# A change to a kernel

A Trainium2 kernel in raw Bass. Each change is traced through the code before it is run; then its result is given, and at the end why.

## The inputs

From the reference program:

~~~python
kernel_name = 'mk_xattn_ffn_d1_seqx_r4_6fd068'
~~~

The reference program's inputs, by name, type and shape:

~~~text
x: float32 [16, 128, 1024]
ctx_4096: float32 [16, 128, 1024]
mask_1x1xSxS2_bk0: bool [1, 1, 128, 128]
L0_xattn_Wq: float32 [1024, 4096]
L0_xattn_Wk: float32 [1024, 1024]
L0_xattn_Wv: float32 [1024, 1024]
L0_xattn_Wo: float32 [4096, 1024]
L0_ffn_W_base: float32 [1024, 1024]
L0_ffn_b_base: float32 [1024]
L0_ffn_W_router: float32 [8, 1024]
L0_ffn_A: float32 [8, 16, 1024]
L0_ffn_B: float32 [8, 1024, 16]
~~~

## The kernel

This version passes the check below. Parts that the changes do not touch are left out, as marked.

~~~python
import concourse.bass as bass
from concourse import mybir
from contextlib import ExitStack
F32 = mybir.dt.float32
F32R = mybir.dt.float32r
U32 = mybir.dt.uint32
U8 = mybir.dt.uint8
I32 = mybir.dt.int32
ALU = mybir.AluOpType
ACT = mybir.ActivationFunctionType
AX = mybir.AxisListType
P = 128
D = 1024
KC = 8
C = 4
T = 512
G = 8
SCALE = 0.08838834764831845
CAP = 30.0
EPS = 1e-5
class Counter:
    def __init__(self, sem, step=1):
        self.sem, self.step, self.value = sem, step, 0
class Item:
    __slots__ = ("engine", "waits", "fn", "counter", "cost", "value", "left", "users", "due", "kb", "landing")
    def __init__(self, engine, waits, fn, counter, cost, kb):
        self.engine, self.waits, self.fn, self.counter = engine, waits, fn, counter
        self.cost, self.kb, self.value, self.left, self.users = cost, kb, None, 0, []
class Queues:
    COST = {"pe": 227, "act": 600, "dve": 640, "pool": 1000, "sp": 340, "flex": 640}
    ENGINES = ("pe", "act", "dve", "pool", "sp")
    SEEN, DMA_SEEN, DMA_NS_PER_KB, SLOW, BACKLOG = 90, 2100, 3.0, 2.2, 2
    def __init__(self):
        self.items, self.landing = [], self.DMA_SEEN
        self.order = {e: [] for e in self.ENGINES}
    def put(self, engine, waits, fn, counter=None, cost=None, kb=None):
        it = Item(engine, [m for m in waits if m is not None], fn, counter,
                  self.COST[engine] if cost is None else cost, kb)
        assert all(m.counter is not None for m in it.waits)
        it.landing = self.landing
        self.items.append(it)
        return it if counter is not None else None
    def arrange(self):
        pe = [i for i in self.items if i.engine == "pe"]
        ready = {e: [] for e in self.COST}
        for n, it in enumerate(self.items):
# ... lines 47 to 54 left out
        for it in pe:
            it.due = now
            now += it.cost
        for it in reversed(self.items):
# ... lines 59 to 64 left out
        def choose(e):
            mine = ready[e]
            if e == "dve":
                mine = mine + ready["flex"]
            elif e == "pool" and not mine and len(ready["dve"]) >= self.BACKLOG:
                mine = ready["flex"]
            if not mine:
                return None
            best = min(mine, key=lambda r: r[:2])
            ready["flex" if best[2].engine == "flex" else e].remove(best)
            return best[2]
# ... lines 76 to 108 left out
        while events:
# ... lines 110 to 115 left out
            else:
                for u in x.users:
                    u.left -= 1
                    if not u.left:
# ... lines 120 to 124 left out
                        else:
                            start(u.engine, now)
        assert sum(len(v) for v in self.order.values()) == len(self.items)
        for e in self.ENGINES:
            for it in self.order[e]:
# ... lines 130 to 134 left out
        for it in self.order[engine]:
# ... lines 136 to 140 left out
                    eng.wait_ge(c.sem, v)
                    seen[c] = v
            ins = it.fn(eng)
            if it.counter is not None:
                ins.then_inc(it.counter.sem, it.counter.step)
KB = 1024
RING = 4
WARM = 20
CROWDED = 3000
CHAIN = "pool"
NB = [0, 5, 2, 6, 4, 7, 3]
def program(nc, xT, xN, ctxT, gran, mask, bias, cst, dram, out):
    kD, vD, vE, qD, XcD, QSD, X2D, x1D, rD = dram
    ctx = ExitStack()
    with ctx:
        start_at = (nc.sbuf_base + 31) // 32 * 32
        top = [start_at]
        def at(name, shape, dt, offset):
            return nc.alloc_sbuf_tensor_at(name, shape, dt, offset=offset)
        def nbytes(shape, dt):
            n = 1 if dt == U8 else 4
            for s in shape[1:]:
                n *= s
            return (n + 31) // 32 * 32
        def sb(name, shape, dt):
            o = top[0]
            top[0] += nbytes(shape, dt)
            return at(name, shape, dt, o)
# ... lines 169 to 175 left out
        r16 = [sb(f"r16{i}", [P, 16], F32) for i in range(2)]
        L1 = sb("L1", [P, T], F32)
        L2 = sb("L2", [P, T], F32)
        d_at = top[0]
        Dt = [sb(f"D{i}", [P, T], F32) for i in range(2)]
        sh = at("sh", [P, T], F32R, d_at)
        sl = at("sl", [P, T], F32R, d_at + 2 * KB)
        big = top[0]
        assert big + 196 * KB <= nc.sbuf_usable_end, (big, nc.sbuf_usable_end)
        def here(name, shape, dt, kb):
            assert kb * KB + nbytes(shape, dt) <= 196 * KB, name
            return at(name, shape, dt, big + int(kb * KB))
# ... lines 188 to 196 left out
        kt = [here(f"kt{i}", [P, T], F32, 168 + 2 * i) for i in range(4)]
# ... lines 198 to 212 left out
        NQW = 6
# ... lines 214 to 223 left out
        Y = here("Y", [P, KC, T], F32, 80)
        qf = [here(f"qf{i}", [P, 4, T], F32, 96 + 8 * i) for i in range(2)]
        r_at = [120, 128, 144, 152]
        Rh = [here(f"Rh{i}", [P, 1024], F32R, r_at[i]) for i in range(RING)]
        Rl = [here(f"Rl{i}", [P, 1024], F32R, r_at[i] + 4) for i in range(RING)]
        RAW = 3
        raw = [here(f"raw{i}", [P, 1024], F32, (112, 116, 136)[i]) for i in range(RAW)]
        RB = here("RB", [P, 4, T], F32, 160)
        stg = [here(f"stg{i}", [P, 2, T], F32R, 168 + 4 * i) for i in range(2)]
        p_at = [140, 176, 180, 184, 188, 192, 28]
        NP = len(p_at)
        Ph = [here(f"Ph{i}", [P, T], F32R, p_at[i]) for i in range(NP)]
        Pl = [here(f"Pl{i}", [P, T], F32R, p_at[i] + 2) for i in range(NP)]
        Pf = [here(f"Pf{i}", [P, T], F32, p_at[i] + 2) for i in range(NP)]
        F2 = [here("F0", [P, KC, 2, T], F32R, 0), here("F1", [P, KC, 2, T], F32R, 80)]
        FY = [here("FY0", [P, KC, T], F32, 32), here("FY1", [P, KC, T], F32, 176)]
        Bth = here("Bth", [P, 1024], F32R, 48)
        Btl = here("Btl", [P, 1024], F32R, 52)
        hwh = here("hwh", [P, T], F32R, 56)
        hwl = here("hwl", [P, T], F32R, 58)
        hwh2 = here("hwh2", [P, T], F32R, 142)
        hwl2 = here("hwl2", [P, T], F32R, 192)
        FS = [here(f"FS{i}", [P, 4, 2, T], F32R, 64 + 96 * i) for i in range(2)]
        hs = here("hs", [P, T], F32, 60)
        lgT = here("lgT", [P, T], F32, 62)
        hw = here("hw", [P, T], F32, 192)
        wx = here("wx", [P, 4, P], F32, 194)
        lg = here("lg", [P, 4, 8], F32, 140.0)
        m8 = here("m8", [P, 4, 8], F32, 140.125)
        ix = here("ix", [P, 4, 8], U32, 140.25)
        ixf = here("ixf", [P, 4, 8], F32, 140.375)
        pr = here("pr", [P, 4, 4], F32, 140.5)
        oh = here("oh", [P, 2, 4, 8], F32, 140.75)
        wt = here("wt", [P, 4, 8], F32, 141.0)
        ps = [ctx.enter_context(nc.psum_tensor(f"ps{i}", [P, 512], F32)) for i in range(8)]
        counters = {}
        def cn(name, step=1):
            name = name if step > 1 else name.split("_")[0]
            if name not in counters:
                counters[name] = Counter(ctx.enter_context(nc.semaphore("s_" + name)), step)
            return counters[name]
        Q = Queues()
        put = Q.put
        def bc(ap, shape):
            return ap.to_broadcast(shape)
        def v4(ap):
            return ap.rearrange("p (b t) -> p b t", b=4)
        def f(ap):
            return ap.bitcast(F32)
        def dma(dst, src, waits, counter, kb, eng="sp"):
            return put(eng, waits, lambda e: e.dma_start(dst, src), cn(counter, 16), None, kb)
        def hi(dst, src, waits, name="hi", cost=None):
            return put("act", waits, lambda e: e.activation(dst, src, ACT.Copy), cn("act_" + name), cost)
        def tt(eng, dst, a, b, op, waits, name, cost=None):
            counter = {e: cn(e) for e in ("dve", "pool")} if eng == "flex" else cn(eng + "_" + name)
            return put(eng, waits, lambda e: e.tensor_tensor(dst, a, b, op), counter, cost)
        def lo(dst, src, hidst, waits, name="lo", eng="flex", cost=None):
            return tt(eng, dst, src, f(hidst), ALU.subtract, waits, name, cost)
        c_set = cn("dve_set")
        m_one = put("dve", [], lambda e: e.memset(f(ones[:, :]), 1.0), c_set)
# ... lines 284 to 287 left out
        def bank():
            b = next(i for i in ring_banks if bank_free[i] is not None)
            ring_banks.remove(b)
            ring_banks.append(b)
            waits, bank_free[b] = bank_free[b], None
            return b, waits
# ... lines 294 to 297 left out
        last_job = [None]
        def flush():
            while pending:
                pending.pop(0)()
        def step(job, evac, bg=1):
            for _ in range(bg):
                if background:
                    t = background.pop(0)
                    if t:
                        t()
            r = job()
            last_job[0] = r[1]
            flush()
            pending.append(lambda: evac(r))
        def three(pe_out, lh, ll, rh, rl, first, last, waits, mark=None, more=False):
            put("pe", waits, lambda e: e.matmul(pe_out, lh, rh, start=first, stop=False, skip_group_check=more))
            put("pe", [], lambda e: e.matmul(pe_out, lh, rl, start=False, stop=False, skip_group_check=more))
            return put("pe", [], lambda e: e.matmul(pe_out, ll, rh, start=False, stop=last, skip_group_check=more), mark)
# ... lines 316 to 330 left out
            def __init__(self, name, raws, highs, lows):
                self.name, self.raws, self.highs, self.lows = name, raws, highs, lows
                self.raw_free = [[] for _ in raws]
                self.free = [[] for _ in highs]
                self.n, self.turn, self.marks = 0, 0, {}
            def split(self, src, h, l, free):
                s = self.turn % len(self.raws)
                r = self.raws[s]
                d = dma(r[:, :], src, self.raw_free[s], f"d_{self.name}{s}", 512)
                a = hi(h, r[:, :], [d] + free, "wh", 1060)
                b = lo(l, r[:, :], h, [a] + free, "wl", "flex", 1200)
                self.turn += 1
                self.raw_free[s] = [a, b]
                return [a, b]
            def split2(self, src, h, l):
                s = self.turn % len(self.raws)
                r = self.raws[s]
                got = []
                for i in range(2):
                    x = slice(512 * i, 512 * i + 512)
                    d = dma(r[:, x], src[:, x], [], f"d_first{self.turn}{i}", 256)
                    a = hi(h[:, x], r[:, x], [d], "wh")
                    got.append([a, lo(l[:, x], r[:, x], h[:, x], [a], "wl")])
                self.turn += 1
                self.raw_free[s] = got[0] + got[1]
                return got
            def granule(self, src):
                w = self.n
                self.n += 1
                s = w % len(self.highs)
                free, self.free[s] = self.free[s], None
                self.marks[w] = self.split(src, self.highs[s][:, :], self.lows[s][:, :], free)
                return w
            def used(self, w, m):
                self.free[w % len(self.highs)] = [m]
            def tiles(self, w, k, width=P):
                o, s = k * width, w % len(self.highs)
                return self.highs[s][:, o:o + width], self.lows[s][:, o:o + width]
        GK, GV, GQ, GO, GB, GA, GBT, GR = 0, 8, 16, 48, 80, 88, 89, 90
        KW = Weights("kraw", kraw, kRh, kRl)
# ... lines 371 to 373 left out
        def ctx_part(W, c, buf, j):
            h, l = bufs[buf]
            m = W.split(ctxT[c, j], h[:, 2 * j:2 * j + 2, :].rearrange("p a t -> p (a t)"),
                        l[:, 2 * j:2 * j + 2, :].rearrange("p a t -> p (a t)"), buf_free[buf])
            buf_marks[buf] = buf_marks[buf][0:2 * j] + [m, m]
        def ctx_load(c, buf, W, parts=range(4)):
            for j in parts:
                ctx_part(W, c, buf, j)
        def k_job(w, buf, last):
            def job():
                b, waits = bank()
                bh, bl = bufs[buf]
                for k in range(KC):
                    lh, ll = KW.tiles(w, k)
                    m = three(ps[b][:, :], lh, ll, bh[:, k, :], bl[:, k, :], k == 0, k == KC - 1,
                              (KW.marks[w] + waits if k == 0 else []) + buf_marks[buf][k],
                              cn("pe_job") if k == KC - 1 else None)
                if last:
                    KW.used(w, m)
                return b, m
            return job
        def k_both():
            got = [bank() for _ in k_first]
            for k in range(KC):
                for w, (b, waits) in enumerate(got):
                    lh, ll = KW.tiles(w, k)
                    m = three(ps[b][:, :], lh, ll, cX[0][:, k, :], cX[1][:, k, :], k == 0, k == KC - 1,
                              (KW.marks[w] + waits if k == 0 else late[w] if k == 4 else []) + buf_marks["X"][k],
                              cn("pe_job") if k == KC - 1 else None)
                    got[w] = b, m if k == KC - 1 else waits
            last_job[0] = m
            return got
        kt_free, kst_free, kst_n = [[], []], [[], []], [0]
        k_store = {}
        def rotate(a, b, tmp, waits, free, name):
            c4, s4 = (bc(x.unsqueeze(1), [P, 4, P]) for x in (cosT, sinT))
            x = tt("dve", v4(tmp[1][:, :]), v4(a), s4, ALU.mult, waits + free, name)
            y = tt("dve", v4(tmp[0][:, :]), v4(b), s4, ALU.mult, waits + free, name)
            x2 = tt("dve", v4(a), v4(a), c4, ALU.mult, waits + [x], name)
            y2 = tt("dve", v4(b), v4(b), c4, ALU.mult, waits + [y], name)
            return [tt("dve", tmp[0][:, :], a, tmp[0][:, :], ALU.subtract, [x2, y], name),
                    tt("dve", tmp[1][:, :], b, tmp[1][:, :], ALU.add, [y2, x], name)]
        def k_evac(c, j, first):
            def go(r):
                (b0, m0), (b1, m1) = first[0], r
                n = j % 2
                got = rotate(ps[b0][:, :], ps[b1][:, :], kt[2 * n:2 * n + 2], [m0, m1, d_c], kt_free[n], "rope")
                bank_free[b0], bank_free[b1] = [got[0]], [got[1]]
                kt_free[n] = []
                for s in range(2):
                    src, z = kt[2 * n + s], kst_n[0] % 2
                    kst_n[0] += 1
                    h = hi(kst[z][:, 0, :], src[:, :], [got[s]] + kst_free[z], "kh")
                    l = lo(kst[z][:, 1, :], src[:, :], kst[z][:, 0, :], [h] + kst_free[z], "kl")
                    kt_free[n] += [h, l]
                    d = dma(kD[c, s, :, 2 * j:2 * j + 2].rearrange("l h p t -> (h p) l t"), f(kst[z][:, :, :]), [h, l],
                            f"d_ks{z}", 512)
                    kst_free[z] = [d]
                    k_store.setdefault(c, []).append(d)
            return go
        vst_free, vst_n, v_store = [[], []], [0], {}
        def v_job(W, w, buf, b4, last):
            def job():
                b, waits = bank()
                bh, bl = bufs[buf]
                for k in range(KC):
                    rh, rl = W.tiles(w + k // 2, k % 2, width=T)
                    xs = slice(b4 * P, b4 * P + P)
                    m = three(ps[b][:, :], bh[:, k, xs], bl[:, k, xs], rh, rl, k == 0, k == KC - 1,
                              (waits if k == 0 else []) + W.marks[w + k // 2] + buf_marks[buf][k],
                              cn("pe_job") if k % 2 else None)
                    if k % 2 and last and b4 == 3:
                        W.used(w + k // 2, m)
                return b, m
            return job
        def v_evac(c, half, b4, vst=vst, vst_free=vst_free, vst_n=vst_n, eng="sp"):
            def go(r):
                b, m = r
                n = vst_n[0] % 2
                vst_n[0] += 1
                h = hi(vst[n][:, 0, :], ps[b][:, :], [m] + vst_free[n], "v")
                l = lo(vst[n][:, 1, :], ps[b][:, :], vst[n][:, 0, :], [h] + vst_free[n], "v", "dve")
                bank_free[b] = [h, l]
                d = [dma(vE[x, b4][:, T * half:T * half + T], f(vst[n][:, x, :]), [h, l], f"d_vs{eng}{n}{x}", 256, eng)
                     for x in range(2)] if c == C - 1 else [
                     dma(vD[4 * half:4 * half + 4, c, x, :, b4, :].rearrange("g t d -> t g d"), f(v4(vst[n][:, x, :])),
                         [h, l], f"d_vs{eng}{n}{x}", 256, eng) for x in range(2)]
                vst_free[n] = d
                v_store.setdefault((c, half), []).extend(d)
# ... lines 463 to 478 left out
            def small(eng, waits, fn, name):
                return put(eng, waits, fn, cn(name), 250)
# ... lines 481 to 497 left out
            def first():
                for i in range(2):
                    s = 2 * (c % 2) + i
                    a = tt("dve", v4(Tt[s][:, :]), bc(ident.unsqueeze(1), [P, 4, P]), bc(mv[:, c, :, i:i + 1], [P, 4, P]),
                           ALU.mult, [st_done[c], d_c] + tt_free[s], "dg")
                    h = hi(Tr[s + 4][:, :], Tt[s][:, :], [a] + tt_free[s + 4], "dg")
                    diag[i] = [h, lo(Tr[s][:, :], Tt[s][:, :], Tr[s + 4][:, :], [h], "dg")]
            def second(i):
                def go():
                    s = 2 * (c % 2) + i
                    b, w = bank()
                    put("pe", diag[i] + [m_one] + w, lambda e: e.matmul(ps[b][:, :], ones[:, :], Tr[s + 4][:, :], start=True, stop=False))
                    m = put("pe", [], lambda e: e.matmul(ps[b][:, :], ones[:, :], Tr[s][:, :], start=False, stop=True), cn("pe_ln"))
                    tt_free[s] = tt_free[s + 4] = [m]
                    dst = xl[c % 2][i]
                    x = put("act", [m] + xl_free[c % 2], lambda e: e.activation(
                        dst[:, :], ps[b][:, :], ACT.Copy, scale=1.0 if i else -1.0), cn("act_ln"))
                    bank_free[b] = [x]
                    spread_m[c, i] = x
# ... lines 517 to 520 left out
        def x_blocks(cp):
# ... lines 522 to 537 left out
            def store(n, k, src, waits, kb, key):
                d = dma(XcD[cp, n, :, k], src, waits, f"d_xs{key}", kb)
                Xc_store.setdefault((cp, n), []).append(d)
                return d
# ... lines 542 to 615 left out
        SRC = [("raw", 0), ("S", 1), ("raw", 1), ("S", 2), ("S", 0), ("raw", 2), ("S", 3)]
# ... lines 617 to 628 left out
        def x_load(cp):
            got = []
            for n in range(7):
                d = [dma(f(Xq[n][:, 2 * k:2 * k + 2, 1, :]), XcD[cp, n, :, 2 * k:2 * k + 2],
                         x_free[n] + Xc_store[cp, n], f"d_xq{n}{k}", 512) for k in range(2)]
                got.append([])
                for k in range(4):
                    a, b = Xq[n][:, k, 0, :], Xq[n][:, k, 1, :]
                    h = hi(a, f(b), [d[k // 2]] + x_free[n], "xqh")
                    got[-1].append([h, lo(b, f(b), a, [h], "xql")])
            return got
        qs_store = {}
        def quad_weights(j, n):
            F, S = qraw[n % 2], Sq[n % 2]
# ... lines 643 to 676 left out
        def q_quad(cp, j, n, x_marks):
# ... lines 678 to 681 left out
            sums = {}
            def product(i, dst, first, waits):
                s, wm, kept = next(weights)
                for k in range(4):
                    lh, ll = qW[s][:, 0, k * P:k * P + P], qW[s][:, 1, k * P:k * P + P]
                    m = three(dst, lh, ll, Xq[i][:, k, 0, :], Xq[i][:, k, 1, :], first and k == 0, k == 3,
                              (wm + waits if k == 0 else []) + x_marks[i][k],
                              cn("pe_q") if k == 3 else None, not first)
                qW_free[s] = [m] + kept
                x_free[i] = [m]
                return m
# ... lines 693 to 750 left out
        OW = Weights("oraw", raw, Rh, Rl)
# ... lines 752 to 765 left out
        def att_load_qk(gi):
            c, g = groups[gi]
            n = gi % 2
            f_marks[gi] = [dma(qf[n][s:P:2, :, :], qD[c, g, s].rearrange("h p t -> p h t"),
                               att_in["f"][n] + q_store[c, g], f"d_qf{n}{s}", 512) for s in range(2)]
            k_marks[gi] = [dma(f(kT[n][s:P:2, :, :]), kD[c, s, :, g].rearrange("l p t -> p l t"),
                               att_in["k"][n] + k_store[c], f"d_kt{n}{s}", 256) for s in range(2)]
        def att_load_v(gi):
            c, g = groups[gi]
            n = gi % 2
            if c == C - 1:
                v_marks[gi] = [dma(f(vT[n][:, x, :, :]), vE[x, :, :, g * P:g * P + P].rearrange("b t d -> t b d"),
                                   att_in["v"][n] + v_store[c, g // 4], f"d_ve{n}{x}", 256) for x in range(2)]
                return
            v_marks[gi] = [dma(f(vT[n][:, :, :, :]).rearrange("p l b d -> p l (b d)"), vD[g, c].rearrange("l t b d -> t l (b d)"),
                               att_in["v"][n] + v_store[c, g // 4], f"d_vt{n}", 512)]
# ... lines 782 to 825 left out
        def att_rows(gi, b):
            i, st = gi % 2, rd_marks[gi]
            rb_marks[gi] = [dma(RB[:, x, :], bc(rD[i, x:x + 1, :], [P, T]), [st] + rb_free[x], f"d_rb{x}", 256, CHAIN) for x in range(4)]
            rd_free[i] = rb_marks[gi]
# ... lines 830 to 849 left out
            def job():
                b, waits = bank()
                s = w % RING
                for h in range(4):
                    o = h * 256 + (n % 2) * P
                    m = three(ps[b][:, :], Rh[s][:, o:o + P], Rl[s][:, o:o + P], Ah[:, 4 * par + h, :], Al[:, 4 * par + h, :],
                              h == 0, h == 3, waits + OW.marks[w] + a_marks[gi] if h == 0 else [], cn("pe_job") if h == 3 else None)
                if n % 2:
                    OW.used(w, m)
                a_war[par] = [m]
                return b, m
            return job
        y_marks, y_acc, x1_store, x_sum = {}, {}, {}, {}
        def y_load(c, j):
            y_marks[c, j] = dma(Y[:, 2 * j:2 * j + 2, :], xT[c][:, 2 * j:2 * j + 2, :], y_free[j], f"d_y{j}", 512)
        ln_free, ln_done = [list(xl_free[0] + xl_free[1])], list(xl_free[0] + xl_free[1])
        d_free = [list(ln_done), list(ln_done)]
        def o_evac(c, g, n):
            def go(r):
                b, m = r
                y = Y[:, n, :]
                if (c, g) == (0, 0):
                    a = put("act", [m] + y_free[n // 2], lambda e: e.activation(y, ps[b][:, :], ACT.Copy), cn("act_o"))
                    bank_free[b] = [a]
                    y_acc[c, n] = [tt("flex", y, y, Y2[:, n, :], ALU.add, [a, y_marks[c, n // 2]], "y")]
                    y2_free.append(y_acc[c, n][0])
                    return
                a = put("dve", [m, y_marks[c, n // 2]] + y_acc.get((c, n), []),
                        lambda e: e.tensor_tensor(y, ps[b][:, :], y, ALU.add), cn("dve_y"))
                bank_free[b] = [a]
                y_acc[c, n] = [a]
                if g == G - 1 and n:
                    x_sum[c] = tt("flex", L2[:, :], Y[:, 0, :] if n == 1 else L2[:, :], y, ALU.add,
                                  y_acc[c, 0] + ln_done + [a] if n == 1 else [x_sum[c], a], "ln")
                if g == G - 1 and n % 2:
                    j = n // 2
                    x1_store[c, j] = dma(x1D[c][:, 2 * j:2 * j + 2, :], Y[:, 2 * j:2 * j + 2, :],
                                         y_acc[c, n - 1] + y_acc[c, n], f"d_x1{j}", 512, CHAIN)
                    y_free[j] = [x1_store[c, j], x_sum[c]]
                    if c < C - 1:
                        y_load(c + 1, j)
            return go
        X2_store = {}
        def ln2(c, n1=6, n2=16):
            st = {}
            y = Y2
            def load():
                d = [dma(Y2[:, 2 * j:2 * j + 2, :], x1D[c][:, 2 * j:2 * j + 2, :], y2_free + [x1_store[c, j]], f"d_y2{j}", 512)
                     for j in range(4)]
                st["y"] = [d[k // 2] for k in range(KC)]
                split([x_sum[c]])
            def split(waits):
                a = hi(sh[:, :], L2[:, :], waits + d_free[0], "lnh")
                st["m"] = [a, lo(sl[:, :], L2[:, :], sh[:, :], [a] + d_free[1], "lnl")]
            def ones_mm():
                b, w = bank()
                put("pe", st["m"] + w + [m_one], lambda e: e.matmul(ps[b][:, :], ones[:, :], sh[:, :], start=True, stop=False))
                m = put("pe", [], lambda e: e.matmul(ps[b][:, :], ones[:, :], sl[:, :], start=False, stop=True), cn("pe_ln"))
                ln_free[0] = d_free[0] = d_free[1] = [m]
                return b, m
            def mean():
                b, m = ones_mm()
                st["negm"] = negm = put("act", [m] + ln_done, lambda e: e.activation(
                    L1[:, :], ps[b][:, :], ACT.Copy, scale=-1.0 / D), cn("act_ln"))
                bank_free[b] = [negm]
                acc, st["x"] = None, []
                for k in range(KC):
                    n = k % 2
                    a = tt("flex", y[:, k, :], y[:, k, :], L1[:, :], ALU.add, [negm, st["y"][k]], "ln")
                    st["x"].append(a)
                    if k == 0:
                        acc = put("act", [a] + ln_free[0], lambda e: e.activation(L2[:, :], y[:, 0, :], ACT.Square), cn("act_ln"))
                    else:
                        s = put("act", [a] + d_free[n], lambda e, k=k, n=n: e.activation(Dt[n][:, :], y[:, k, :], ACT.Square), cn("act_ln"))
                        acc = tt("flex", L2[:, :], L2[:, :], Dt[n][:, :], ALU.add, [s, acc], "ln")
                        d_free[n] = [acc]
                split([acc])
            def rstd():
                b, m = ones_mm()
                cd = cn("dve_ln")
                v = put("dve", [m], lambda e: e.tensor_scalar(L2[:, :], ps[b][:, :], 1.0 / D, EPS, ALU.mult, ALU.add), cd)
                bank_free[b] = [v]
                s = put("act", [v] + d_free[0], lambda e: e.activation(Dt[0][:, :], L2[:, :], ACT.Sqrt), cn("act_ln"), 3100)
                r = put("dve", [s] + d_free[1], lambda e: e.reciprocal(Dt[1][:, :], Dt[0][:, :]), cd, 3350)
                x = tt("flex", Dt[0][:, :], Dt[1][:, :], Dt[1][:, :], ALU.mult, [r], "ln")
                x = tt("flex", Dt[0][:, :], Dt[0][:, :], L2[:, :], ALU.mult, [x], "ln")
                x = put("dve", [x], lambda e: e.tensor_scalar(Dt[0][:, :], Dt[0][:, :], -0.5, 1.5, ALU.mult, ALU.add), cd)
                rs = tt("flex", L2[:, :], Dt[0][:, :], Dt[1][:, :], ALU.mult, [x], "ln")
                d_free[0] = d_free[1] = [rs]
                done = []
                for k in range(KC):
                    n = k % 2
                    u = tt("flex", Dt[n][:, :], y[:, k, :], L2[:, :], ALU.mult, d_free[n] + [st["x"][k], rs], "ln")
                    s = stg_n[0] % 2
                    stg_n[0] += 1
                    h = hi(stg[s][:, 0, :], Dt[n][:, :], [u] + stg_free[s], "x2h")
                    l = lo(stg[s][:, 1, :], Dt[n][:, :], stg[s][:, 0, :], [h] + stg_free[s], "x2l")
                    d = dma(X2D[c, :, k], f(stg[s][:, :, :]), [h, l], f"d_x2{s}", 512, CHAIN)
                    stg_free[s] = [d]
                    X2_store.setdefault(c, []).append(d)
                    d_free[n] = [h, l]
                    done += [h, l]
                ln_done[:] = done
                y2_free[:] = done
            return [load] + [None] * n1 + [mean] + [None] * n2 + [rstd]
        bufs["V"], buf_free["V"], buf_marks["V"] = cV, x_free[0] + x_free[1], []
        fills = []
        stg_v = [[0]]
        def v_quarter(w, j, banks, waits):
            for b4, b in enumerate(banks):
                xs = slice(b4 * P, b4 * P + P)
                for k in (2 * j, 2 * j + 1):
                    rh, rl = OW.tiles(w, k % 2, width=T)
                    m = three(ps[b][:, :], cV[0][:, k, xs], cV[1][:, k, xs], rh, rl, k == 0, k == KC - 1,
                              (waits[b4] if k == 0 else []) + OW.marks[w] + buf_marks["V"][k],
                              cn("pe_job") if k == KC - 1 or (b4 == 3 and k % 2) else None)
                if j == 3:
                    v_evac(3, 0, b4, stg, stg_free, stg_n, CHAIN)((b, m))
            OW.used(w, m)
        def filler():
            banks = [ring_banks[0], obanks[0], ring_banks[1], ring_banks[2]]
            waits = [bank_free[ring_banks[0]], ob_free[0], bank_free[ring_banks[1]], bank_free[ring_banks[2]]]
            for j in range(4):
                ctx_part(OW, 3, "V", j)
                w = OW.granule(gran[GV + j])
                yield lambda w=w, j=j: v_quarter(w, j, banks, waits)
            ob_free[0] = bank_free[obanks[0]]
            w = [OW.granule(gran[GV + 4 + i]) for i in range(4)][0]
            for b4 in range(4):
                yield lambda b4=b4: step(v_job(OW, w, "V", b4, True), v_evac(3, 1, b4, stg, stg_free, stg_n, CHAIN))
        att_load_qk(0)
        att_load_v(0)
# ... lines 982 to 1036 left out
        f_free = [early + sum(qhl_free, []), early + x1_last]
# ... lines 1038 to 1043 left out
        last_stores = []
        def f_load(c):
            n = c % 2
            m = [dma(f(F2[n][:, 2 * j:2 * j + 2, :, :]), X2D[c, :, 2 * j:2 * j + 2], f_free[n] + X2_store[c], f"d_f{n}{j}", 1024)
                 for j in range(4)]
            return [x for x in m for _ in range(2)]
        def f_job(w, c, fm, router=False, last=True):
            def job():
                b, waits = bank()
                X = F2[c % 2]
                for k in range(KC):
                    lh, ll = OW.tiles(w, k)
                    wait = (OW.marks[w] + waits if k == 0 else []) + [fm[k]]
                    mark = cn("pe_job") if k == KC - 1 else None
                    if router:
                        put("pe", wait, lambda e, lh=lh, k=k: e.matmul(ps[b][:, :], lh, X[:, k, 0, :], start=k == 0, stop=False))
                        m = put("pe", [], lambda e, lh=lh, k=k: e.matmul(ps[b][:, :], lh, X[:, k, 1, :], start=False, stop=k == KC - 1), mark)
                    else:
                        m = three(ps[b][:, :], lh, ll, X[:, k, 0, :], X[:, k, 1, :], k == 0, last and k == KC - 1, wait, mark)
                OW.used(w, m)
                return b, m
            return job
        def logits(st, lgT=lgT):
            for i in range(4):
                m = put("pe", [st["lgT"], d_c] + tb_free[0] if i == 0 else [], lambda e, i=i: e.transpose(
                    Tb[:, i * P:i * P + P], lgT[:, i * P:i * P + P], ident), cn("pe_t") if i == 3 else None, 107)
            return m
        def top2(m):
            c = cn("dve_r")
            chain = []
            def dv(waits, fn):
                chain[:] = [put("dve", waits + chain, fn, c, 150)]
                return chain[0]
# ... lines 1077 to 1096 left out
            return dv([u], lambda e: e.tensor_copy(
                wx[:, :, :].rearrange("p i (e r) -> p (i e) r", r=16),
                bc(wt[:, :, :].rearrange("p i e -> p (i e)").unsqueeze(2), [P, 32, 16])))
        def act_evac(st, name, dst, free=None):
            def go(r):
                b, m = r
                st[name] = put("act", [m] + (c_free[0] if free is None else free), lambda e: e.activation(dst[:, :], ps[b][:, :], ACT.Copy), cn("act_h"))
                bank_free[b] = [st[name]]
            return go
        def spread(st, hwh=hwh, hwl=hwl, hw_marks=hw_marks, hw_free=hw_free, hs=hs):
            for i in range(4):
                m = put("pe", [st["wx"]] + tb_free[0] if i == 0 else [], lambda e, i=i: e.transpose(
                    Tb[:, i * P:i * P + P], wx[:, i, :], ident), cn("pe_t") if i == 3 else None, 107)
            a = tt("dve", hw[:, :], Tb[:, :], hs[:, :], ALU.mult, [m, st["hs"]], "h")
            tb_free[0] = [a]
            x = hi(hwh[:, :], hw[:, :], [a] + hw_free, "hw")
            y = lo(hwl[:, :], hw[:, :], hwh[:, :], [x] + hw_free, "hw")
            hw_marks[0] = [x, y]
            c_free[0] = [x, y]
# ... lines 1116 to 1132 left out
        fm = f_load(0)
        for c in range(2):
# ... lines 1135 to 1141 left out
            OW.marks[w].append(put("dve", OW.marks[w], lambda e, rh=rh, rl=rl: e.tensor_copy(rh, f(rl)), cn("dve_r2"), 130))
            step(f_job(w, c, fm, router=True), act_evac(st, "lgT", lgT))
            step(f_job(OW.granule(gran[GA]), c, fm), act_evac(st, "hs", hs))
            opened = []
            nfm = None
            for n in range(8):
                step(f_job(OW.granule(gran[GB + n]), c, fm, last=False), lambda r: None, bg=4)
                opened.append((n, ring_banks[-1]))
                if c == 0 and n == 2:
                    bt_m = OW.split(gran[GBT], Bth[:, :], Btl[:, :], misc)
                if n == 0:
                    flush()
                    st["wx"] = top2(logits(st))
                    if c + 1 < C - 1:
                        nfm = f_load(c + 1)
                elif n == 3:
                    spread(st)
                if n >= 4:
                    while opened:
                        base_close(c, *opened.pop(0), st)
            f_free[c % 2] = [last_job[0]]
            fy_free[c % 2] = st["stores"]
            fm = nfm
        flush()
        while background:
            x = background.pop(0)
            if x:
                x()
        Fm = [fm, f_load(3)]
        sts = [{"y": [dma(FY[i][:, 2 * j:2 * j + 2, :], x1D[2 + i][:, 2 * j:2 * j + 2, :], fy_free[i] + [x1_store[2 + i, j]],
                          f"d_fy{i}{j}", 512) for j in range(4)]} for i in range(2)]
        parts = [(hwh, hwl), (hwh2, hwl2)]
        hw_m = [[[]], [[]]]
        hw_f = [list(hw_free), list(c_free[0])]
        fs_free = [list(y2_free), sum(rb_free, []) + sum(stg_free, [])]
        scratch = [(L1, L2)]
        scratch_free = [list(ln_done)]
        route_to = [(lgT, hs), (Dt[0], Dt[1])]
        scratch_n = [0]
        y_last = {(i, n): [sts[i]["y"][n // 2]] for i in range(2) for n in range(KC)}
        y_stores = []
        def block(i, half):
            return [(F2[i][:, 4 * half + k, 0, :], F2[i][:, 4 * half + k, 1, :], [Fm[i][4 * half + k]]) for k in range(4)]
        def block_sum(z, a, b, op):
            got = []
            for k in range(4):
                q = scratch_n[0] % len(scratch)
                scratch_n[0] += 1
                t, u = scratch[q]
                waits = a[k][2] + b[k][2] + scratch_free[q]
                x = tt("flex", t[:, :], f(a[k][0]), f(b[k][0]), op, waits, "fs")
                y = tt("flex", u[:, :], f(a[k][1]), f(b[k][1]), op, waits, "fs")
                x = tt("flex", t[:, :], t[:, :], u[:, :], ALU.add, [x, y], "fs")
                h = hi(FS[z][:, k, 0, :], t[:, :], [x] + fs_free[z], "fs")
                l = lo(FS[z][:, k, 1, :], t[:, :], FS[z][:, k, 0, :], [h] + fs_free[z], "fs")
                scratch_free[q] = [h, l]
                got.append((FS[z][:, k, 0, :], FS[z][:, k, 1, :], [h, l]))
            return got
        def weights(p, a, b=None, op=None):
            w, slots, got = OW.n, [], []
            OW.n += 1
            s = w % len(OW.highs)
            free, OW.free[s] = OW.free[s], None
            for i, kh in (a, b) if b else (a,):
                z = OW.turn % len(OW.raws)
                OW.turn += 1
                n = GB + 4 * i + 2 * p
                got.append(dma(OW.raws[z][:, :].rearrange("p (q x) -> p q x", q=2),
                               gran[n:n + 2, :, 512 * kh:512 * kh + 512].rearrange("q p x -> p q x"), OW.raw_free[z],
                               f"d_{OW.name}{z}", 512))
                slots.append(z)
            r = OW.raws[slots[0]]
            if b:
                got = [tt("flex", r[:, :], r[:, :], OW.raws[slots[1]][:, :], op, got, "ws", 1200)]
                OW.raw_free[slots[1]] = got
            h = hi(OW.highs[s][:, :], r[:, :], got + free, "wh", 1060)
            l = lo(OW.lows[s][:, :], r[:, :], OW.highs[s][:, :], [h] + free, "wl", "flex", 1200)
            OW.raw_free[slots[0]] = [h, l]
            OW.marks[w] = [h, l]
            return w
        def lora(b, i, n, first):
            ns = slice(n * P, n * P + P)
            return three(ps[b][:, :], Bth[:, ns], Btl[:, ns], parts[i][0][:, :], parts[i][1][:, :], first, True,
                         hw_m[i][0] + bt_m, cn("pe_l"))
        def m_job(w, q, X, more=None):
            def job():
                b, waits = bank()
                s = w % len(OW.highs)
                for k in range(4):
                    o = 512 * q + P * k
                    xh, xl, xm = X[k]
                    m = three(ps[b][:, :], OW.highs[s][:, o:o + P], OW.lows[s][:, o:o + P], xh, xl, k == 0, k == 3 and not more,
                              (OW.marks[w] + waits if k == 0 else []) + xm, cn("pe_job") if k == 3 else None)
                if q == 1:
                    OW.used(w, m)
                used = m
                if more:
                    m = lora(b, *more, False)
                return b, m, used
            return job
        def lora_job(i, n):
            def job():
                b, waits = bank()
                put("pe", waits + hw_m[i][0] + bt_m, lambda e: e.matmul(
                    ps[b][:, :], Bth[:, n * P:n * P + P], parts[i][0][:, :], start=True, stop=False))
                put("pe", [], lambda e: e.matmul(ps[b][:, :], Bth[:, n * P:n * P + P], parts[i][1][:, :], start=False, stop=False))
                return b, put("pe", [], lambda e: e.matmul(
                    ps[b][:, :], Btl[:, n * P:n * P + P], parts[i][0][:, :], start=False, stop=True), cn("pe_l"))
            return job
        def y_store(i, n):
            j = n // 2
            if (i, n // 4) == (0, 0) and n >= 2:
                y_stores.append(dma(out[2][:, n, :], FY[0][:, n, :], y_last[0, n], f"d_last{4 + n}", 256))
            elif n % 2:
                y_stores.append(dma(out[2 + i][:, 2 * j:2 * j + 2, :], FY[i][:, 2 * j:2 * j + 2, :], y_last[i, n - 1] + y_last[i, n],
                                    f"d_out{j}" if i else f"d_qf{j // 2}{j % 2}", 512))
        def m_evac(goes, biased=False, final=()):
            def go(r):
                b, m = r[0], r[1]
                bank_free[b] = []
                for i, n, op in goes:
                    y = FY[i][:, n, :]
                    if biased:
                        a = put("dve", [m, d_b] + y_last[i, n], lambda e, y=y, n=n: e.scalar_tensor_tensor(
                            y, ps[b][:, :], bs[:, n:n + 1], y, ALU.add, ALU.add), cn("dve_out"))
                    else:
                        a = tt("dve", y, y, ps[b][:, :], op, [m] + y_last[i, n], "fy")
                    y_last[i, n] = [a]
                    bank_free[b].append(a)
                for i, n in final:
                    y_store(i, n)
            return go
        def route(i):
            w = OW.granule(gran[GR])
            rh, rl = (x[w % RING][:, :].rearrange("p (k c) -> p k c", k=KC)[:, :, 8:16] for x in (Rh, Rl))
            OW.marks[w].append(put("dve", OW.marks[w], lambda e, rh=rh, rl=rl: e.tensor_copy(rh, f(rl)), cn("dve_r2"), 130))
            step(f_job(w, 2 + i, Fm[i], router=True), act_evac(sts[i], "lgT", route_to[i][0], ln_done if i else None))
            step(f_job(OW.granule(gran[GA]), 2 + i, Fm[i]), act_evac(sts[i], "hs", route_to[i][1], ln_done if i else None))
        plus, minus = ALU.add, ALU.subtract
        B11, B21, B12, B22 = block(0, 0), block(0, 1), block(1, 0), block(1, 1)
        def product(X, a, b, op, goes, z=None, more=None, after={}, final=()):
            for n in range(4):
                if n % 2 == 0:
                    w = weights(n // 2, a, b, op)
                step(m_job(w, n % 2, X, (more[0], 4 * more[1] + n) if more else None),
                     m_evac([(i, 4 * half + n, o) for i, half, o in goes], bool(more), [(i, 4 * half + n) for i, half in final]))
                if n in after:
                    flush()
                    after[n]()
            if z is not None:
                fs_free[z] = [last_job[0]]
        def choose(i):
            sts[i]["wx"] = top2(logits(sts[i], route_to[i][0]))
        def weigh(i):
            spread(sts[i], parts[i][0], parts[i][1], hw_m[i], hw_f[i], route_to[i][1])
        route(0)
        product(B11, (1, 0), (1, 1), plus, [(0, 1, plus), (1, 1, minus)], after={0: lambda: choose(0)})
        product(block_sum(0, B21, B11, minus), (1, 1), None, None, [(0, 0, plus), (0, 1, plus)], z=0)
        route(1)
        product(block_sum(1, B11, B22, plus), (0, 0), (1, 1), plus, [(0, 0, plus), (1, 1, plus)], z=1,
                after={1: lambda: weigh(0), 2: lambda: choose(1)})
        for n in range(4, 8):
            step(lora_job(0, n), m_evac([(0, n, plus)], True, [(0, n)]))
        product(block_sum(0, B12, B22, minus), (0, 0), None, None, [(1, 0, plus), (1, 1, plus)], z=0)
        X = block_sum(1, B11, B12, plus)
        product(B22, (0, 0), (0, 1), plus, [(0, 0, minus), (1, 0, plus)], after={3: lambda: weigh(1)})
        product(X, (1, 0), (0, 0), minus, [(1, 1, plus)], z=1, more=(1, 1), final=[(1, 1)])
        for n in range(4):
            step(lora_job(1, n), m_evac([(1, n, plus)], True, [(1, n)]))
        product(block_sum(0, B21, B22, plus), (0, 1), (1, 1), minus, [(0, 0, plus)], z=0, more=(0, 0), final=[(0, 0)])
        flush()
        last_stores += y_stores
        for m in sum(out_last, last_stores):
            put("sp", [m], lambda e: e.nop(), None, 0)
        Q.arrange()
        block = ctx.enter_context(nc.Block())
        @block.sync
        def _(eng):
            Q.run("sp", eng)
        @block.scalar
        def _(eng):
            Q.run("act", eng)
        @block.vector
        def _(eng):
            Q.run("dve", eng)
        @block.gpsimd
        def _(eng):
            Q.run("pool", eng)
        @block.tensor
        def _(eng):
            Q.run("pe", eng)
def kernel(**inputs):
# ... lines 1334 to 1336 left out
    def arr(name):
        return np.ascontiguousarray(np.asarray(inputs[name]))
# ... lines 1339 to 1350 left out
    A = arr("L0_ffn_A").reshape(1, P, KC, P).transpose(0, 3, 2, 1).reshape(1, P, 1024)
    Bt = arr("L0_ffn_B").transpose(0, 2, 1).reshape(1, P, 1024)
    R = np.zeros((1, P, KC, P), np.float32)
    R[0, :, :, 0:8] = R[0, :, :, 8:16] = arr("L0_ffn_W_router").reshape(8, KC, P).transpose(2, 1, 0)
    R = R.reshape(1, P, 1024)
# ... lines 1356 to 1361 left out
    cst = np.concatenate([np.concatenate([cos, cos], 0), np.concatenate([sin, sin], 0), np.eye(P),
                          np.tile(np.arange(8), (P, 1))], axis=1).astype(np.float32)
    nc = bacc.Bacc("TRN2", target_bir_lowering=False, num_devices=1)
    arrays = {"xT": xT, "xN": xN, "ctxT": ctxT, "gran": gran, "mask": mask, "bias": bias, "cst": cst}
    aps = {n: nc.dram_tensor(n, a.shape, mybir.dt.from_np(a.dtype), kind="ExternalInput").ap() for n, a in arrays.items()}
    kD = nc.dram_tensor("kD", [C, 2, 2, G, 64, T], F32).ap()
    vD = nc.dram_tensor("vD", [G, C, 2, P, 4, P], F32).ap()
    vE = nc.dram_tensor("vE", [2, 4, P, 1024], F32).ap()
    qD = nc.dram_tensor("qD", [C, G, 2, 4, 64, T], F32).ap()
    XcD = nc.dram_tensor("XcD", [2, 7, P, 4, T], F32).ap()
    QSD = nc.dram_tensor("QSD", [16, 4, P, 2, T], F32).ap()
    X2D = nc.dram_tensor("X2D", [C, P, KC, 2, T], F32).ap()
    x1D = nc.dram_tensor("x1D", [C, P, KC, T], F32).ap()
    rD = nc.dram_tensor("rD", [2, 4, T], F32).ap()
    out = nc.dram_tensor("out", [C, P, KC, T], F32, kind="ExternalOutput").ap()
    program(nc, aps["xT"], aps["xN"], aps["ctxT"], aps["gran"], aps["mask"], aps["bias"], aps["cst"],
            (kD, vD, vE, qD, XcD, QSD, X2D, x1D, rD), out)
    r = run_bass_kernel_spmd(nc, [arrays], core_ids=[0])
    got = np.asarray(r.results[0]["out"])
    return np.ascontiguousarray(got.transpose(0, 3, 2, 1)).reshape(16, 128, 1024)
~~~

## The check

Each version is built for the chip and then run in the instruction-level simulator with its race detector on. The run must end, and the outputs must be finite and agree with the reference within bounds. A version can fail by a data race, a semaphore race, a deadlock, NaN or inf, wrong values, a read of memory that it has not written, or a refusal by the build. The simulator fills memory that was never written with NaN and refuses most reads of bytes that still belong to an earlier tile. The race detector takes semaphore waits and drains, with what follows from them, as order. Queue order serves between TensorE's matmuls and transposes, except in the row-tile case below; on another engine it does not order a compute instruction's write after an earlier compute instruction's read, whatever the distance. It also counts as data races, when nothing orders them, two engines on one PSUM bank and 32-partition quadrant, reads included; two matmuls from different row tiles of one tiling mode into one bank and quadrant; and two Pool instructions in which different Q7 cores both read or both write the same 16 partitions, the cores being counted from each operand's start partition. A wait on an engine's compute instruction covers its earlier compute instructions. Most reads of SBUF or PSUM bytes last written under another tensor's name are refused, padding included.

## Change 1, to the kernel above

~~~diff
--- before.py
+++ after.py
@@ -150,7 +150,7 @@
 CHAIN = "pool"
 NB = [0, 5, 2, 6, 4, 7, 3]
 def program(nc, xT, xN, ctxT, gran, mask, bias, cst, dram, out):
-    kD, vD, vE, qD, XcD, QSD, X2D, x1D, rD = dram
+    kD, vD, vE, qD, XcD, QSD, X2D, x1D, rD, X2F = dram
     ctx = ExitStack()
     with ctx:
         start_at = (nc.sbuf_base + 31) // 32 * 32
@@ -243,6 +243,7 @@
         hwl = here("hwl", [P, T], F32R, 58)
         hwh2 = here("hwh2", [P, T], F32R, 142)
         hwl2 = here("hwl2", [P, T], F32R, 192)
+        FSf = [here(f"FSf{i}", [P, 4, 2, T], F32, 64 + 96 * i) for i in range(2)]
         FS = [here(f"FS{i}", [P, 4, 2, T], F32R, 64 + 96 * i) for i in range(2)]
         hs = here("hs", [P, T], F32, 60)
         lgT = here("lgT", [P, T], F32, 62)
@@ -889,7 +890,7 @@
                     if c < C - 1:
                         y_load(c + 1, j)
             return go
-        X2_store = {}
+        X2_store, X2F_store = {}, {}
         def ln2(c, n1=6, n2=16):
             st = {}
             y = Y2
@@ -948,6 +949,10 @@
                     stg_free[s] = [d]
                     X2_store.setdefault(c, []).append(d)
                     d_free[n] = [h, l]
+                    if c >= 2:
+                        d = dma(X2F[c - 2, :, k], Dt[n][:, :], [u], f"d_vs{CHAIN}{n}0", 256, CHAIN)
+                        X2F_store.setdefault(c, []).append(d)
+                        d_free[n] = [h, l, d]
                     done += [h, l]
                 ln_done[:] = done
                 y2_free[:] = done
@@ -1174,10 +1179,7 @@
         hw_m = [[[]], [[]]]
         hw_f = [list(hw_free), list(c_free[0])]
         fs_free = [list(y2_free), sum(rb_free, []) + sum(stg_free, [])]
-        scratch = [(L1, L2)]
-        scratch_free = [list(ln_done)]
         route_to = [(lgT, hs), (Dt[0], Dt[1])]
-        scratch_n = [0]
         y_last = {(i, n): [sts[i]["y"][n // 2]] for i in range(2) for n in range(KC)}
         y_stores = []
         def block(i, half):
@@ -1185,16 +1187,12 @@
         def block_sum(z, a, b, op):
             got = []
             for k in range(4):
-                q = scratch_n[0] % len(scratch)
-                scratch_n[0] += 1
-                t, u = scratch[q]
-                waits = a[k][2] + b[k][2] + scratch_free[q]
-                x = tt("flex", t[:, :], f(a[k][0]), f(b[k][0]), op, waits, "fs")
-                y = tt("flex", u[:, :], f(a[k][1]), f(b[k][1]), op, waits, "fs")
-                x = tt("flex", t[:, :], t[:, :], u[:, :], ALU.add, [x, y], "fs")
-                h = hi(FS[z][:, k, 0, :], t[:, :], [x] + fs_free[z], "fs")
-                l = lo(FS[z][:, k, 1, :], t[:, :], FS[z][:, k, 0, :], [h] + fs_free[z], "fs")
-                scratch_free[q] = [h, l]
+                x, y = FSf[z][:, k, 0, :], FSf[z][:, k, 1, :]
+                d = [dma(dst, X2F[i, :, 4 * half + k], fs_free[z] + [X2F_store[2 + i][4 * half + k]], f"d_{name}{z}{k % 2}", 256)
+                     for dst, (i, half), name in ((x, a, "kt"), (y, b, "qf"))]
+                u = tt("flex", y, x, y, op, d, "fs")
+                h = hi(FS[z][:, k, 0, :], y, [u], "fs")
+                l = lo(FS[z][:, k, 1, :], y, FS[z][:, k, 0, :], [h], "fs")
                 got.append((FS[z][:, k, 0, :], FS[z][:, k, 1, :], [h, l]))
             return got
         def weights(p, a, b=None, op=None):
@@ -1254,7 +1252,7 @@
                 y_stores.append(dma(out[2][:, n, :], FY[0][:, n, :], y_last[0, n], f"d_last{4 + n}", 256))
             elif n % 2:
                 y_stores.append(dma(out[2 + i][:, 2 * j:2 * j + 2, :], FY[i][:, 2 * j:2 * j + 2, :], y_last[i, n - 1] + y_last[i, n],
-                                    f"d_out{j}" if i else f"d_qf{j // 2}{j % 2}", 512))
+                                    f"d_out{j}" if i else f"d_y{j}", 512))
         def m_evac(goes, biased=False, final=()):
             def go(r):
                 b, m = r[0], r[1]
@@ -1278,7 +1276,7 @@
             step(f_job(w, 2 + i, Fm[i], router=True), act_evac(sts[i], "lgT", route_to[i][0], ln_done if i else None))
             step(f_job(OW.granule(gran[GA]), 2 + i, Fm[i]), act_evac(sts[i], "hs", route_to[i][1], ln_done if i else None))
         plus, minus = ALU.add, ALU.subtract
-        B11, B21, B12, B22 = block(0, 0), block(0, 1), block(1, 0), block(1, 1)
+        B11, B22 = block(0, 0), block(1, 1)
         def product(X, a, b, op, goes, z=None, more=None, after={}, final=()):
             for n in range(4):
                 if n % 2 == 0:
@@ -1296,19 +1294,19 @@
             spread(sts[i], parts[i][0], parts[i][1], hw_m[i], hw_f[i], route_to[i][1])
         route(0)
         product(B11, (1, 0), (1, 1), plus, [(0, 1, plus), (1, 1, minus)], after={0: lambda: choose(0)})
-        product(block_sum(0, B21, B11, minus), (1, 1), None, None, [(0, 0, plus), (0, 1, plus)], z=0)
+        product(block_sum(0, (0, 1), (0, 0), minus), (1, 1), None, None, [(0, 0, plus), (0, 1, plus)], z=0)
         route(1)
-        product(block_sum(1, B11, B22, plus), (0, 0), (1, 1), plus, [(0, 0, plus), (1, 1, plus)], z=1,
+        product(block_sum(1, (0, 0), (1, 1), plus), (0, 0), (1, 1), plus, [(0, 0, plus), (1, 1, plus)], z=1,
                 after={1: lambda: weigh(0), 2: lambda: choose(1)})
         for n in range(4, 8):
             step(lora_job(0, n), m_evac([(0, n, plus)], True, [(0, n)]))
-        product(block_sum(0, B12, B22, minus), (0, 0), None, None, [(1, 0, plus), (1, 1, plus)], z=0)
-        X = block_sum(1, B11, B12, plus)
+        product(block_sum(0, (1, 0), (1, 1), minus), (0, 0), None, None, [(1, 0, plus), (1, 1, plus)], z=0)
+        X = block_sum(1, (0, 0), (1, 0), plus)
         product(B22, (0, 0), (0, 1), plus, [(0, 0, minus), (1, 0, plus)], after={3: lambda: weigh(1)})
         product(X, (1, 0), (0, 0), minus, [(1, 1, plus)], z=1, more=(1, 1), final=[(1, 1)])
         for n in range(4):
             step(lora_job(1, n), m_evac([(1, n, plus)], True, [(1, n)]))
-        product(block_sum(0, B21, B22, plus), (0, 1), (1, 1), minus, [(0, 0, plus)], z=0, more=(0, 0), final=[(0, 0)])
+        product(block_sum(0, (0, 1), (1, 1), plus), (0, 1), (1, 1), minus, [(0, 0, plus)], z=0, more=(0, 0), final=[(0, 0)])
         flush()
         last_stores += y_stores
         for m in sum(out_last, last_stores):
@@ -1373,9 +1371,10 @@
     X2D = nc.dram_tensor("X2D", [C, P, KC, 2, T], F32).ap()
     x1D = nc.dram_tensor("x1D", [C, P, KC, T], F32).ap()
     rD = nc.dram_tensor("rD", [2, 4, T], F32).ap()
+    X2F = nc.dram_tensor("X2F", [2, P, KC, T], F32).ap()
     out = nc.dram_tensor("out", [C, P, KC, T], F32, kind="ExternalOutput").ap()
     program(nc, aps["xT"], aps["xN"], aps["ctxT"], aps["gran"], aps["mask"], aps["bias"], aps["cst"],
-            (kD, vD, vE, qD, XcD, QSD, X2D, x1D, rD), out)
+            (kD, vD, vE, qD, XcD, QSD, X2D, x1D, rD, X2F), out)
     r = run_bass_kernel_spmd(nc, [arrays], core_ids=[0])
     got = np.asarray(r.results[0]["out"])
     return np.ascontiguousarray(got.transpose(0, 3, 2, 1)).reshape(16, 128, 1024)
~~~

### Trace

1. The diff, hunk by hunk.
- `program` unpacks a tenth DRAM tensor, `X2F`.
- `FSf[0]`, `FSf[1]` are F32 names at 64 KB and 160 KB, over the bytes of `FS[0]`, `FS[1]`.
- `X2F_store` is a dictionary of store marks.
- `ln2` gains, for `c >= 2`, a Pool-queue DMA from `Dt[n]` to `X2F[c - 2, :, k]` on `d_vspool{n}0`; its mark goes into `d_free[n]`.
- `scratch`, `scratch_free`, `scratch_n` are removed.
- `block_sum` now loads two fp32 blocks into `FSf[z]` on `d_kt{z}{k % 2}` and `d_qf{z}{k % 2}`, combines them in place, then splits them into `FS[z]`.
- `y_store` for `i == 0` moves from `d_qf..` to `d_y{j}`.
- `B21` and `B12` go; `block_sum` calls take index pairs.
- `X2F` is created as [2, P, KC, T] and passed.

2. Shapes and legality. `X2F[i, :, 4 * half + k]` is [128, 512] fp32, and so are `FSf[z][:, k, 0, :]` and `Dt[n][:, :]`. The DMAs neither cast nor touch PSUM. The combining op has two SBUF inputs, both starting at partition 0, so they share a quadrant. `FSf[1]` spans 160 to 176 KB, inside the 196 KB limit asserted in `here`. These operands are legal.

3. Names over shared bytes in `block_sum`, k = 0, z = 0. The DMAs write x = `FSf[0][:,0,0,:]` and y = `FSf[0][:,0,1,:]`. `u` reads both and writes y under `FSf`. `hi` reads y and writes `FS[0][:,0,0,:]` after `[u]`, so the read of x is over. `lo` reads y, still last written under `FSf`, and `FS[0][:,0,0,:]`, last written under `FS`; it writes `FS[0][:,0,1,:]` after `[h]`. PE then reads both halves under `FS`. On a later trip the DMA waits `fs_free[z]`, the last job of the product that read them. Every name matches its writer.

4. Arithmetic. The first call has a = (0,1), b = (0,0), minus: block 21 minus block 11, as `B21, B11, minus` had it. (0,0),(1,1) is B11 + B22; (1,0),(1,1) is B12 - B22; (0,0),(1,0) is B11 + B12; (0,1),(1,1) is B21 + B22. The `dst, (i, half), name` tuple puts a in x and b in y, and `y = x op y`. Signs and indices agree. The fp32 value stored is `Dt[n]` before its split, so precision does not fall.

5. Is `X2F` written before it is read? `X2F_store[2 + i]` gets one mark per k in order, so entry `4 * half + k` is the right one. The background list is drained before the last part, so the marks for c = 3 should exist by then; some of the queuing lines are left out. The load waits the exact store. This RAW is closed.

6. Semaphores of the new loads. The `dma` helper calls `cn(counter, 16)`, which returns one Counter per full name. For z = 0:
- k = 0: `d_kt00`, `d_qf00`
- k = 1: `d_kt01`, `d_qf01`
- k = 2: `d_kt00`, `d_qf00`
- k = 3: `d_kt01`, `d_qf01`

Let `d_kt00` stand at V after attention. k = 0 is given V + 16, and k = 2 is given V + 32. Is the k = 2 DMA held until the k = 0 one is complete? Its waits are `fs_free[z] + [X2F_store[2 + i][4 * half + k]]`. `fs_free[0]` is `list(y2_free)`, the same for all four k. The store marks are for c = 2, k = 6, and say nothing about the load of k = 0. The destinations for k = 0 and k = 2 are distinct slots of `FSf[0]`, so no buffer wait links them. Both go to the SP queue and may be in flight together.

7. What that does to the waiter. `u` for k = 0 waits `d_kt00 >= V + 16`. The Trainium skill's DMA page says a DMA raises its semaphore by +1 from each of up to 16 engines that finish independently, and warns that two DMAs in flight on one semaphore can satisfy the first wait before the first transfer has landed. Thus increments of k = 2 can meet the wait meant for k = 0. The same holds on `d_qf00`, `d_kt01` and `d_qf01`. SP queue order does not help, since completion is not FIFO per issuing engine. Part of `run` and `arrange` is left out; the printed wait code only issues `eng.wait_ge(c.sem, v)`, and the dependencies it is given hold no edge from k = 0 to k = 2.

8. A contrast within the printed code: `f_load` names `d_f{n}{j}` by all four j, and `Weights.split` reuses `d_{name}{s}` only behind `raw_free[s]`, whose marks waited on the previous DMA. In `block_sum` neither guard is present.

9. Reuse of `d_vspool{n}0` in `ln2`. k and k + 2 share n, and `u` of k + 2 waits `d_free[n]`, which contains d. From ln2(2) to ln2(3), `split` waits `d_free[0]` and `d_free[1]` before the PE mark replaces them. Within `ln2` the count is clean. Against the c = 3 `v_evac` stores, the order goes through parts left out; that stays open and is not counted.

10. Does anyone overwrite `Dt` while an X2F store reads it? `ln_done[:] = done`, and `done` holds only h and l. `route(1)` passes `ln_done` as `free` to `act_evac` with `route_to[1] = (Dt[0], Dt[1])`. The ACT write of `Dt[0]` thus waits h, l and a PE job fed by `X2D` loads; nothing printed waits for the c = 3, k = 6 store out of `Dt[0]` or the k = 7 store out of `Dt[1]`. The marks of those two stores in `X2F_store[3]` are first waited in `block_sum(1, (0, 0), (1, 1), plus)`, queued after `route(1)`. Pool issue order is not completion. This is possibly a second fault, an unordered write after a DMA read.

11. The remaining hunks. `d_y{j}` for the output stores with i = 0 was last used by `y_load`, whose marks every `o_evac` consumed. Only j = 0, 1 (n = 1, 3) and n < 4 pass through that branch for i = 0, because n >= 2 of half 0 takes `d_last` when `n // 4 == 0`; the upper half uses j = 2, 3. Each j occurs at most once. The removed scratch users took their waits on L1 and L2 with them, and no new user of L1 or L2 appears.

12. Weighing. Step 7 is met at the first `block_sum`, ahead of `route(1)`: four loads per semaphore pair with no order, present on every arrangement because no dependency exists. Step 10 is a possible data race later in program order. The forecast is that the check stops on a semaphore race at `d_kt00` or `d_qf00`, with the `Dt` race as the runner-up.

Verdict before the run: it fails with a semaphore race (chance of passing: 5 in 100).

### Result

The version failed with a semaphore race.

~~~text
SemaphoreRace: DVE (I-11345) waits for semaphore $187 s_d_kt00 >= 272, which can be met by SP (I-2585) (incremented it to 272) and also by SP (I-2591) (incremented it to 288): on hardware the wait may pass after either.
~~~

## Trying a fix

Steps 6 and 7 found this: DVE's wait `s_d_kt00 >= 272` is `u` for an earlier load, SP (I-2585) lands the count at 272, and SP (I-2591), two `k` later on the same `d_kt{z}{k % 2}`, raises it to 288. Each load must wait for the pair two `k` before. Step 10's missing store mark is mended too.

~~~diff
--- before.py
+++ after.py
@@ -951,9 +951,9 @@
                     d_free[n] = [h, l]
                     if c >= 2:
-                        d = dma(X2F[c - 2, :, k], Dt[n][:, :], [u], f"d_vs{CHAIN}{n}0", 256, CHAIN)
+                        d = dma(X2F[c - 2, :, k], Dt[n][:, :], [h, l], f"d_vs{CHAIN}{n}0", 256, CHAIN)
                         X2F_store.setdefault(c, []).append(d)
                         d_free[n] = [h, l, d]
                     done += [h, l]
-                ln_done[:] = done
+                ln_done[:] = done + d_free[0] + d_free[1]
                 y2_free[:] = done
             return [load] + [None] * n1 + [mean] + [None] * n2 + [rstd]
@@ -1186,9 +1186,11 @@
             return [(F2[i][:, 4 * half + k, 0, :], F2[i][:, 4 * half + k, 1, :], [Fm[i][4 * half + k]]) for k in range(4)]
         def block_sum(z, a, b, op):
-            got = []
+            got, past = [], [[], []]
             for k in range(4):
                 x, y = FSf[z][:, k, 0, :], FSf[z][:, k, 1, :]
-                d = [dma(dst, X2F[i, :, 4 * half + k], fs_free[z] + [X2F_store[2 + i][4 * half + k]], f"d_{name}{z}{k % 2}", 256)
+                d = [dma(dst, X2F[i, :, 4 * half + k], fs_free[z] + past[k % 2] + [X2F_store[2 + i][4 * half + k]],
+                         f"d_{name}{z}{k % 2}", 256)
                      for dst, (i, half), name in ((x, a, "kt"), (y, b, "qf"))]
+                past[k % 2] = d
                 u = tt("flex", y, x, y, op, d, "fs")
                 h = hi(FS[z][:, k, 0, :], y, [u], "fs")
~~~

The later load now starts only after both loads two `k` earlier are complete, so its increments follow those that `u` counts. Between calls `fs_free[z]` gives the order. `ln_done` now holds the last two `X2F` stores, so `route(1)` cannot overwrite `Dt` early. Waiting `[h, l]` also puts those stores behind the staging buffer's V stores. No semaphore or space is added. Left-out lines around `filler` and the attention loads remain the risk. Chance of passing: 82 in 100.

The patched version passed the check.

The pass confirms that the added wait closes the reported race; the patched version was not run on a chip. It cures the fault and gives up the overlap of loads two `k` apart. "Each load must wait for the pair" is too strong: the previous load on its own semaphore is enough. The `ln_done` and `[h, l]` hunks were not tested alone. That the latter follows the V stores is partly a guess: the start of `stg_n` is left out.

## Why change 1 failed

A wait for a count is safe from a later DMA on the same semaphore only if that DMA's increments come after the wait or after the increments it counted. The Trainium skill's DMA page gives the ground: engines post their increments separately, so a second DMA in flight can fill the first one's count.

Before the change `block_sum` issued no DMA. It read blocks that `f_load` had brought in, with a separate semaphore for each `n` and `j`, so no load in it could fill another's count.

On a chip `u` could read a block that has not landed; that harm was not run.

The trace in hindsight. The forecast was right; steps 6 and 7 decided it. Step 11 is false: "Only j = 0, 1 (n = 1, 3)". For i = 0, n = 3 takes `d_last`, so the `d_y` branch gets n = 1, 5, 7, that is j = 0, 2, 3; each is used once, so nothing followed from the slip. The message does not report step 10, and the patched version added the `Dt` store marks to `ln_done` in the same run. The printed lines of the failing version name no wait on the marks of the c = 3, k = 6 and k = 7 `X2F` stores ahead of `route(1)`. Steps 5 and 9 leaned on left-out lines.

To carry over. When a change adds DMAs that share a semaphore and a wait counts one of them but not a later one, check that the later one is ordered after the previous DMA on it has completed, or after the wait that counts that DMA; a separate destination and a shared issuing queue give no such order.
